# A change to a kernel

A Trainium2 kernel in Tile for eight cores. Each change is traced through the code before it is run; then its result is given, and at the end why.

## The inputs

From the reference program:

~~~python
kernel_name = 'mk_prb_d1_jaxref_r8_114a4e'
~~~

The reference program's inputs, by name, type and shape, before any split over the cores:

~~~text
L0_attn_x: bfloat16 [4, 512, 256]
L0_attn_wq: bfloat16 [256, 2048]
L0_attn_w_down: bfloat16 [256, 128]
L0_attn_w_up: bfloat16 [128, 4096]
L0_attn_wo: bfloat16 [2048, 256]
L0_ffn_gate_w: bfloat16 [8, 256]
L0_ffn_w1: bfloat16 [8, 256, 176]
L0_ffn_w2: bfloat16 [8, 176, 256]
L0_ffn_w3: bfloat16 [8, 256, 176]
L0_ffn_sw1: bfloat16 [256, 176]
L0_ffn_sw2: bfloat16 [176, 256]
L0_ffn_sw3: bfloat16 [256, 176]
~~~

## The kernel

This version passes the check below.

~~~python
import numpy as np
import ml_dtypes
import concourse.bass as bass
import concourse.tile as tile
from concourse import mybir
from concourse.masks import make_identity
from concourse.kernels.custom_comms.operand import get_peer_info
from concourse.libnrt import ArmIdentity
BF = mybir.dt.bfloat16
F32 = mybir.dt.float32
U32 = mybir.dt.uint32
ACTF = mybir.ActivationFunctionType
ALU = mybir.AluOpType
ET = mybir.EngineType
def input_shard_spec():
    return {
        "L0_attn_x": (("core_a", "core_b"), None, None),
        "L0_attn_wq": (None, "hbm"),
        "L0_attn_w_up": (None, "hbm"),
        "L0_attn_wo": ("hbm", None),
        "L0_ffn_w1": ("hbm", None, None),
        "L0_ffn_w3": ("hbm", None, None),
        "L0_ffn_w2": ("hbm", None, None),
        "L0_ffn_sw1": (None, "hbm"),
        "L0_ffn_sw3": (None, "hbm"),
        "L0_ffn_sw2": ("hbm", None),
    }
def rope_tables():
    inv = 1.0 / 10000.0 ** (np.arange(0, 128, 2, dtype=np.float32) / np.float32(128))
    ang = np.arange(512, dtype=np.float32)[:, None] * inv[None, :].astype(np.float32)
    cos = np.cos(ang).T
    sin = np.sin(ang).T
    cos = np.concatenate([cos, cos], 0).astype(ml_dtypes.bfloat16)
    sin = np.concatenate([sin, sin], 0).astype(ml_dtypes.bfloat16)
    return np.ascontiguousarray(np.stack([cos, sin], 1))
def kernel(tc, ins, outs):
    nc = tc.nc
    x = ins["L0_attn_x"]
    out = outs[0]
    pid = nc.vector.partition_id()
    cs_dram = nc.inline_tensor(rope_tables(), name="rope_cs")
    from contextlib import ExitStack
    with ExitStack() as st:
        cpool = st.enter_context(tc.sbuf_pool(name="const", bufs=1))
        wpool = st.enter_context(tc.sbuf_pool(name="weights", bufs=1))
        apool = st.enter_context(tc.sbuf_pool(name="acts", bufs=1))
        rpool = st.enter_context(tc.sbuf_pool(name="rope", bufs=2))
        ppool = st.enter_context(tc.sbuf_pool(name="probs", bufs=2))
        opool = st.enter_context(tc.sbuf_pool(name="onorm", bufs=3))
        psp = st.enter_context(tc.psum_pool(name="ps", bufs=8))
        def smt():
            return psp.tile([128, 512], F32, name="bank")
        x_sb = apool.tile([128, 4, 256], BF, name="x_sb")
        xv = x.rearrange("b (i p) d -> p (b i) d", p=128)
        nc.sync.dma_start(x_sb[:, 0:2, :], xv[:, 0:2, :])
        nc.scalar.dma_start(x_sb[:, 2:4, :], xv[:, 2:4, :])
        wd = wpool.tile([128, 2, 128], BF, name="wd")
        nc.sync.dma_start(wd[:], ins["L0_attn_w_down"].rearrange("(p k) c -> p k c", k=2))
        gw_sb = wpool.tile([8, 256], BF, name="gw_sb")
        nc.sync.dma_start(gw_sb[:], ins["L0_ffn_gate_w"][:, :])
        wup = wpool.tile([128, 8, 2, 128], BF, name="wup")
        nc.sync.dma_start(wup[:].rearrange("p h s c -> p (h s c)"), ins["L0_attn_w_up"][:, :])
        wq = wpool.tile([128, 2, 1024], BF, name="wq")
        nc.sync.dma_start(wq[:], ins["L0_attn_wq"].rearrange("(p k) c -> p k c", k=2))
        cs = wpool.tile([128, 2, 512], BF, name="cs")
        nc.sync.dma_start(cs[:], cs_dram[:, :, :])
        w1 = wpool.tile([128, 4, 2, 176], BF, name="w1")
        w3 = wpool.tile([128, 4, 2, 176], BF, name="w3")
        sw1 = wpool.tile([128, 2, 88], BF, name="sw1")
        sw3 = wpool.tile([128, 2, 88], BF, name="sw3")
        nc.sync.dma_start(w1[:], ins["L0_ffn_w1"].rearrange("e (p k) h -> p e k h", k=2))
        nc.sync.dma_start(w3[:], ins["L0_ffn_w3"].rearrange("e (p k) h -> p e k h", k=2))
        nc.sync.dma_start(sw1[:], ins["L0_ffn_sw1"].rearrange("(p k) h -> p k h", k=2))
        nc.sync.dma_start(sw3[:], ins["L0_ffn_sw3"].rearrange("(p k) h -> p k h", k=2))
        wo = wpool.tile([128, 8, 256], BF, name="wo")
        nc.sync.dma_start(wo[:], ins["L0_attn_wo"].rearrange("(h p) d -> p h d", p=128))
        w2 = wpool.tile([128, 7, 256], BF, name="w2")
        w2f = ins["L0_ffn_w2"].rearrange("e h d -> (e h) d")
        sw2 = ins["L0_ffn_sw2"]
        nc.sync.dma_start(w2[:, 0:5, :], w2f[0:640, :].rearrange("(j p) d -> p j d", p=128))
        nc.sync.dma_start(w2[0:64, 5, :], w2f[640:704, :])
        nc.sync.dma_start(w2[64:128, 5, :], sw2[0:64, :])
        nc.sync.dma_start(w2[0:24, 6, :], sw2[64:88, :])
        scr = cpool.tile([128, 2], F32, name="scr")
        nc.vector.memset(scr[:], 1.0)
        nc.scalar.activation(scr[:, 0:1], scr[:, 1:2], ACTF.Sqrt)
        ident = cpool.tile([128, 128], BF, name="ident")
        make_identity(nc, ident[:])
        warm = cpool.tile([128, 512], BF, name="warm")
        nc.gpsimd.memset(warm[:], 0.0)
        wps = smt()
        def warmup(n):
            for _ in range(n):
                nc.tensor.matmul(wps[:], lhsT=warm[:, 0:128], rhs=warm[:], start=True, stop=True)
        warmup(4)
        negm = cpool.tile([128, 896], F32, name="negm")
        nc.gpsimd.memset(negm[:], 0.0)
        nc.gpsimd.affine_select(negm[:], negm[:], pattern=[[-1, 896]], compare_op=ALU.is_ge, fill=-1e37, base=384, channel_multiplier=1)
        ones = cpool.tile([128, 128], BF, name="ones")
        nc.vector.memset(ones[:], 1.0)
        iota8 = cpool.tile([128, 8], F32, name="iota8")
        nc.gpsimd.iota(iota8[:], pattern=[[1, 8]], base=0, channel_multiplier=0, allow_small_or_imprecise_dtypes=True)
        iown = cpool.tile([128, 4], F32, name="iown")
        nc.vector.tensor_copy(iown[:], iota8[:, bass.ds((pid % 2) * 4, 4)])
        ckv1 = apool.tile([128, 4, 129], BF, name="ckv1")
        nc.vector.memset(ckv1[:, :, 128:129], 1.0)
        def tr_x(src, dst, eng):
            v = src[:].rearrange("p i (d k) -> p i k d", k=2)
            for h in range(2):
                ps = smt()
                pb = ps[:].bitcast(BF)[:, 0:512].rearrange("p (k t) -> p k t", k=2)
                for i in range(2):
                    for k in range(2):
                        nc.tensor.transpose(pb[:, k, i * 128 : (i + 1) * 128], v[:, 2 * h + i, k, :], ident[:])
                eng[h](dst[:, :, h * 256 : h * 256 + 256], pb)
        xT = apool.tile([128, 2, 512], BF, name="xT")
        tr_x(x_sb, xT, [nc.scalar.copy, nc.scalar.copy])
        warmup(4)
        stats = apool.tile([128, 4, 6], F32, name="stats")
        mv = apool.tile([128, 4, 2], F32, name="mv")
        for i in range(4):
            nc.vector.bn_stats(stats[:, i, :], x_sb[:, i, :])
            nc.vector.bn_aggr(mv[:, i, :], stats[:, i, :])
        vare = apool.tile([128, 4], F32, name="vare")
        nc.vector.tensor_scalar(vare[:], mv[:, :, 1], 1e-5, None, ALU.add)
        sd = apool.tile([128, 4], F32, name="sd")
        nc.scalar.activation(sd[:], vare[:], ACTF.Sqrt)
        rstd = apool.tile([128, 4], F32, name="rstd")
        nc.vector.reciprocal(rstd[:], sd[:])
        xn = apool.tile([128, 4, 256], BF, name="xn")
        for i in range(4):
            nc.vector.tensor_scalar(xn[:, i, :], x_sb[:, i, :], mv[:, i, 0:1], rstd[:, i : i + 1], ALU.subtract, ALU.mult)
        scr2 = cpool.tile([128, 1], F32, name="scr2")
        nc.scalar.activation(scr2[:], sd[:, 0:1], ACTF.Exp, scale=-1.0)
        xnT = apool.tile([128, 2, 512], BF, name="xnT")
        tr_x(xn, xnT, [nc.vector.tensor_copy, nc.vector.tensor_copy])
        gwT = apool.tile([128, 2, 8], BF, name="gwT")
        gps = smt()
        gpb = gps[:].bitcast(BF)[:, 0:16].rearrange("p (k e) -> p k e", k=2)
        gv = gw_sb[:].rearrange("e (d k) -> e k d", k=2)
        for k in range(2):
            nc.tensor.transpose(gpb[:, k, :], gv[:, k, :], ident[0:8, 0:8])
        nc.vector.tensor_copy(gwT[:], gpb)
        lps = smt()
        for k in range(2):
            nc.tensor.matmul(lps[:, 32:40], lhsT=ones[:], rhs=gwT[:, k, :], start=(k == 0), stop=(k == 1))
        for i in range(4):
            for k in range(2):
                nc.tensor.matmul(
                    lps[:, i * 8 : i * 8 + 8], lhsT=xT[:, k, i * 128 : (i + 1) * 128], rhs=gwT[:, k, :], start=(k == 0), stop=(k == 1)
                )
        mG = apool.tile([128, 4, 8], F32, name="mG")
        nc.vector.tensor_tensor(
            mG[:], lps[:, 32:40].unsqueeze(1).to_broadcast([128, 4, 8]), mv[:, :, 0:1].to_broadcast([128, 4, 8]), ALU.mult
        )
        lg = apool.tile([128, 4, 8], F32, name="lg")
        nc.vector.tensor_tensor(lg[:], lps[:, 0:32].rearrange("p (i e) -> p i e", e=8), mG[:], ALU.subtract)
        lg2 = apool.tile([128, 4, 8], F32, name="lg2")
        nc.vector.tensor_tensor(lg2[:], lg[:], rstd[:].unsqueeze(2).to_broadcast([128, 4, 8]), ALU.mult)
        eg = apool.tile([128, 4, 8], F32, name="eg")
        nc.scalar.activation(eg[:], lg2[:], ACTF.Exp, scale=-1.0)
        nc.vector.tensor_scalar(eg[:], eg[:], 1.0, None, ALU.add)
        sg = apool.tile([128, 4, 8], F32, name="sg")
        nc.vector.reciprocal(sg[:], eg[:])
        mx = apool.tile([128, 4, 8], F32, name="mx")
        mi = apool.tile([128, 4, 8], U32, name="mi")
        for i in range(4):
            nc.vector.max(mx[:, i, :], sg[:, i, :])
            nc.vector.max_index(mi[:, i, :], mx[:, i, :], sg[:, i, :])
        mif = apool.tile([128, 4, 2], F32, name="mif")
        nc.vector.tensor_copy(mif[:], mi[:, :, 0:2])
        den = apool.tile([128, 4], F32, name="den")
        nc.vector.scalar_tensor_tensor(den[:], mx[:, :, 0], 1e-20, mx[:, :, 1], ALU.add, ALU.add)
        rden = apool.tile([128, 4], F32, name="rden")
        nc.vector.reciprocal(rden[:], den[:])
        wts = apool.tile([128, 4, 2], F32, name="wts")
        nc.vector.scalar_tensor_tensor(
            wts[:], mx[:, :, 0:2], 1.25, rden[:].unsqueeze(2).to_broadcast([128, 4, 2]), ALU.mult, ALU.mult
        )
        eq = apool.tile([128, 4, 2, 4], F32, name="eq")
        nc.vector.tensor_tensor(
            eq[:], iown[:].unsqueeze(1).unsqueeze(1).to_broadcast([128, 4, 2, 4]), mif[:].unsqueeze(3).to_broadcast([128, 4, 2, 4]), ALU.is_equal
        )
        nc.vector.tensor_tensor(eq[:], eq[:], wts[:].unsqueeze(3).to_broadcast([128, 4, 2, 4]), ALU.mult)
        cown = apool.tile([128, 4, 4], F32, name="cown")
        nc.vector.tensor_tensor(cown[:], eq[:, :, 0, :], eq[:, :, 1, :], ALU.add)
        ckvT = apool.tile([128, 512], BF, name="ckvT")
        ps = smt()
        for k in range(2):
            nc.tensor.matmul(ps[:], lhsT=wd[:, k, :], rhs=xnT[:, k, :], start=(k == 0), stop=(k == 1))
        nc.scalar.copy(ckvT[:], ps[:])
        wk = wpool.tile([128, 4, 2, 2, 64], BF, name="wk")
        for s in range(2):
            nc.gpsimd.tensor_copy(wk[:, :, s], wup[:, :, 0, :].rearrange("p (g a) (c s) -> p g s a c", g=4, s=2)[:, :, s])
        wqv = wq[:].rearrange("p k (g c s) -> p k g s c", g=4, s=2)
        cos_b = cs[:, 0:1, :].to_broadcast([128, 2, 512])
        sin_b = cs[:, 1:2, :].to_broadcast([128, 2, 512])
        kr_all = apool.tile([128, 4, 2, 512], BF, name="kr_all")
        qr_all = apool.tile([128, 4, 2, 512], BF, name="qr_all")
        def rope(name, g, mm):
            raw = rpool.tile([128, 2, 512], BF, name=name + "raw", bufs=3)
            for h in range(2):
                ps = smt()
                mm(ps, h)
                nc.scalar.copy(raw[:, h, :], ps[:])
            A = rpool.tile([128, 2, 512], BF, name=name + "A")
            B = rpool.tile([128, 2, 512], BF, name=name + "B")
            nc.vector.tensor_tensor(A[:], raw[:], cos_b, ALU.mult)
            (nc.vector if g == 0 else nc.gpsimd).tensor_tensor(B[:], raw[:], sin_b, ALU.mult)
            rot = (kr_all if name == "k" else qr_all)[:, g]
            nc.vector.tensor_tensor(rot[:, 0, :], A[:, 0, :], B[:, 1, :], ALU.subtract)
            nc.vector.tensor_tensor(rot[:, 1, :], A[:, 1, :], B[:, 0, :], ALU.add)
            return rot
        def kproj(g):
            def mm(ps, h):
                nc.tensor.matmul(ps[:], lhsT=wk[:, g, h].rearrange("p a c -> p (a c)"), rhs=ckvT[:], start=True, stop=True)
            return rope("k", g, mm)
        def qproj(g):
            def mm(ps, h):
                for k in range(2):
                    nc.tensor.matmul(ps[:], lhsT=wqv[:, k, g, h, :], rhs=xnT[:, k, :], start=(k == 0), stop=(k == 1))
            return rope("q", g, mm)
        kr = [None] * 4
        qr = [None] * 4
        def proj(g):
            kr[g] = kproj(g)
            qr[g] = qproj(g)
        proj(0)
        ps = smt()
        for i in range(4):
            for k in range(2):
                nc.tensor.matmul(
                    ps[:, i * 128 : (i + 1) * 128], lhsT=xnT[:, k, i * 128 : (i + 1) * 128], rhs=wd[:, k, :], start=(k == 0), stop=(k == 1)
                )
        nc.scalar.copy(ckv1[:, :, 0:128], ps[:].rearrange("p (i c) -> p i c", c=128))
        gt = apool.tile([128, 4, 792], BF, name="gt")
        def moe_up(i, c):
            segs = (0, 1) if c == 0 else (2, 3)
            ts = slice(i * 128, (i + 1) * 128)
            hu = []
            for wt, swt in ((w1, sw1), (w3, sw3)):
                ps = smt()
                hu.append(ps)
                for k in range(2):
                    nc.tensor.matmul(
                        ps[:, 0:352].rearrange("p (e h) -> p e h", e=2),
                        lhsT=xnT[:, k, ts],
                        rhs=wt[:, segs[0] : segs[0] + 2, k, :],
                        start=(k == 0),
                        stop=(k == 1),
                    )
                if c == 1:
                    for k in range(2):
                        nc.tensor.matmul(ps[:, 352:440], lhsT=xnT[:, k, ts], rhs=swt[:, k, :], start=(k == 0), stop=(k == 1))
            hps, ups = hu
            width = 352 if c == 0 else 440
            th = opool.tile([128, 440], F32, name="th", bufs=2)
            nc.scalar.activation(th[:, 0:width], hps[:, 0:width], ACTF.Tanh, scale=0.5)
            sl = opool.tile([128, 440], BF, name="sl")
            nc.vector.scalar_tensor_tensor(sl[:, 0:width], th[:, 0:width], 1.0, hps[:, 0:width], ALU.add, ALU.mult)
            for n, e in enumerate(segs):
                nc.vector.scalar_tensor_tensor(
                    gt[:, i, e * 176 : e * 176 + 176],
                    ups[:, n * 176 : n * 176 + 176],
                    cown[:, i, e : e + 1],
                    sl[:, n * 176 : n * 176 + 176],
                    ALU.mult,
                    ALU.mult,
                )
            if c == 1:
                nc.vector.scalar_tensor_tensor(gt[:, i, 704:792], ups[:, 352:440], 0.5, sl[:, 352:440], ALU.mult, ALU.mult)
        gT = apool.tile([128, 7, 512], BF, name="gT")
        def gtr(m):
            w = 24 if m == 6 else 128
            ps = smt()
            pb = ps[:].bitcast(BF)[:, 0:512]
            for i in range(4):
                nc.tensor.transpose(pb[0:w, i * 128 : (i + 1) * 128], gt[:, i, m * 128 : m * 128 + w], ident[:])
            (nc.scalar.copy if m % 2 else nc.vector.tensor_copy)(gT[0:w, m, :], pb[0:w, :])
        wvT = wpool.tile([128, 8, 128], BF, name="wvT")
        wvo = wpool.tile([128, 8, 256], BF, name="wvo")
        def wvo_tr():
            ps = smt()
            pb = ps[:].bitcast(BF).rearrange("p (h l) -> p h l", h=8)
            for h in range(8):
                nc.tensor.transpose(pb[:, h, :], wup[:, h, 1, :], ident[:])
            nc.vector.tensor_copy(wvT[:], pb)
        def wvo_mm(g):
            ps = smt()
            pv = ps[:].rearrange("p (b d) -> p b d", d=256)
            for h in range(2):
                nc.tensor.matmul(pv[:, h, :], lhsT=wvT[:, g * 2 + h, :], rhs=wo[:, g * 2 + h, :], start=True, stop=True)
            nc.scalar.copy(wvo[:, g * 2 : g * 2 + 2, :], pv)
        oT = apool.tile([128, 8, 512], BF, name="oT")
        ri_all = apool.tile([128, 4, 4, 2], F32, name="ri_all")
        SCALE = 128.0 ** -0.5
        pts = [None] * 4
        POFF = [0, 512, 1024, 896]
        def scores(g):
            pt = ppool.tile([128, 2, 1280], BF, name="pt")
            pts[g] = pt
            for js in ((0,), (1, 3), (2,)):
                scs = [smt(), smt()]
                o0 = POFF[js[0]]
                n = 0
                for j in js:
                    w = 512 - 128 * j
                    for s in range(2):
                        for a in range(2):
                            pr = slice(a * 64, a * 64 + 64)
                            nc.tensor.matmul(
                                scs[a][:, n : n + w],
                                lhsT=kr[g][pr, s, j * 128 : (j + 1) * 128],
                                rhs=qr[g][pr, s, j * 128 : 512],
                                start=(s == 0),
                                stop=(s == 1),
                            )
                    n += w
                for a in range(2):
                    nc.scalar.activation(pt[:, a, o0 : o0 + n], scs[a][:, 0:n], ACTF.Exp, scale=SCALE)
                for j in js:
                    dg = pt[:, :, POFF[j] : POFF[j] + 128]
                    nc.gpsimd.affine_select(dg, dg, pattern=[[0, 2], [1, 128]], compare_op=ALU.is_ge, fill=0.0, base=0, channel_multiplier=-1)
        def attv(g, i):
            pt = pts[g]
            av = smt()
            for a in range(2):
                for j in range(i + 1):
                    c0 = POFF[j] + (i - j) * 128
                    nc.tensor.matmul(
                        av[:, a * 129 : a * 129 + 129],
                        lhsT=pt[:, a, c0 : c0 + 128],
                        rhs=ckv1[:, j, :],
                        start=(j == 0),
                        stop=(j == i),
                    )
            avv = av[:, 0:258].rearrange("p (a c) -> p a c", c=129)
            ri = ri_all[:, g, i, :]
            nc.vector.reciprocal(ri, avv[:, :, 128])
            on = opool.tile([128, 2, 128], BF, name="on")
            nc.vector.tensor_tensor(on[:], avv[:, :, 0:128], ri.unsqueeze(2).to_broadcast([128, 2, 128]), ALU.mult)
            ab = av[:].bitcast(BF)[:, 768:1024].rearrange("p (a t) -> p a t", a=2)
            for a in range(2):
                nc.tensor.transpose(ab[:, a, :], on[:, a, :], ident[:])
            nc.scalar.copy(oT[:, 2 * g : 2 * g + 2, i * 128 : (i + 1) * 128], ab)
        base = apool.tile([128, 4, 256], F32, name="base")
        part = apool.tile([128, 4, 256], BF, name="part")
        pos = [None] * 4
        def out_a(i):
            po = smt()
            pos[i] = po
            ts = slice(i * 128, (i + 1) * 128)
            for m in range(7):
                w = 24 if m == 6 else 128
                nc.tensor.matmul(po[:, 0:256], lhsT=gT[0:w, m, ts], rhs=w2[0:w, m, :], start=(m == 0), stop=(m == 6))
        def out_base(i):
            nc.vector.scalar_tensor_tensor(base[:, i, :], x_sb[:, i, :], 0.5, pos[i][:, 0:256], ALU.mult, ALU.add)
        def out_b(i):
            po = smt()
            ts = slice(i * 128, (i + 1) * 128)
            for h in range(8):
                nc.tensor.matmul(po[:, 0:256], lhsT=oT[:, h, ts], rhs=wvo[:, h, :], start=(h == 0), stop=(h == 7))
            nc.vector.tensor_tensor(part[:, i, :], base[:, i, :], po[:, 0:256], ALU.add)
        def safe_attention():
            with tc.For_i(0, 4) as g:
                with tc.For_i(0, 4) as i:
                    ql = opool.tile([128, 2, 128], BF, name="ql")
                    nc.vector.tensor_copy(ql[:], qr_all[:, bass.ds(g, 1), :, bass.ds(i * 128, 128)].rearrange("p o s t -> p (o s) t"))
                    kl = opool.tile([128, 2, 512], BF, name="kl")
                    nc.vector.tensor_copy(kl[:], kr_all[:, bass.ds(g, 1), :, :].rearrange("p o s t -> p (o s) t"))
                    for a in range(2):
                        pr = slice(a * 64, a * 64 + 64)
                        sc = smt()
                        for s in range(2):
                            nc.tensor.matmul(
                                sc[:],
                                lhsT=ql[pr, s, :],
                                rhs=kl[pr, s, :],
                                start=(s == 0),
                                stop=(s == 1),
                            )
                        sf = rpool.tile([128, 512], F32, name="sf")
                        nc.vector.tensor_tensor(sf[:], sc[:], negm[:, bass.ds(384 - i * 128, 512)], ALU.add)
                        nm = opool.tile([128, 1], F32, name="nm")
                        nc.vector.reduce_max(nm[:], sf[:], axis=mybir.AxisListType.X)
                        nc.vector.tensor_scalar(nm[:], nm[:], -SCALE, None, ALU.mult)
                        pf = opool.tile([128, 512], BF, name="pf")
                        nc.scalar.activation(pf[:], sf[:], ACTF.Exp, bias=nm[:], scale=SCALE)
                        tp = smt()
                        tb = tp[:].bitcast(BF)
                        for j in range(4):
                            nc.tensor.transpose(tb[:, j * 128 : (j + 1) * 128], pf[:, j * 128 : (j + 1) * 128], ident[:])
                        pT = opool.tile([128, 512], BF, name="pT")
                        nc.vector.tensor_copy(pT[:], tb[:, 0:512])
                        av = smt()
                        for j in range(4):
                            nc.tensor.matmul(
                                av[:, 0:129], lhsT=pT[:, j * 128 : (j + 1) * 128], rhs=ckv1[:, j, :], start=(j == 0), stop=(j == 3)
                            )
                        rs = opool.tile([128, 1], F32, name="rs")
                        nc.vector.reciprocal(rs[:], av[:, 128:129])
                        o1 = opool.tile([128, 128], BF, name="o1")
                        nc.vector.tensor_scalar(o1[:], av[:, 0:128], rs[:], None, ALU.mult)
                        ot = smt()
                        ob = ot[:].bitcast(BF)[:, 0:128]
                        nc.tensor.transpose(ob, o1[:], ident[:])
                        nc.vector.tensor_copy(oT[:, bass.ds(g * 2 + a, 1), bass.ds(i * 128, 128)].rearrange("p o t -> p (o t)"), ob)
        moe_up(0, 0)
        moe_up(0, 1)
        proj(1)
        scores(0)
        moe_up(1, 0)
        moe_up(1, 1)
        proj(2)
        wvo_tr()
        scores(1)
        for i in range(4):
            attv(0, i)
        moe_up(2, 0)
        moe_up(2, 1)
        proj(3)
        for p in range(4):
            wvo_mm(p)
        scores(2)
        for i in range(4):
            attv(1, i)
        moe_up(3, 0)
        moe_up(3, 1)
        scores(3)
        for i in range(4):
            gtr(i)
            attv(2, i)
        for i in range(4):
            attv(3, i)
        rif = ri_all[:].rearrange("p a b c -> p (a b c)")
        rcl = apool.tile([128, 32], F32, name="rcl")
        nc.vector.tensor_scalar(rcl[:], rif, 1e-25, 1e25, ALU.max, ALU.min)
        bad = apool.tile([128, 32], BF, name="bad")
        nc.vector.tensor_tensor(bad[:], rcl[:], rif, ALU.not_equal)
        bps = smt()
        nc.tensor.matmul(bps[0:1, 0:32], lhsT=ones[:, 0:1], rhs=bad[:], start=True, stop=True)
        flag = apool.tile([1, 1], mybir.dt.int32, name="flag")
        nc.vector.reduce_max(flag[:], bps[0:1, 0:32], axis=mybir.AxisListType.X)
        for m in range(4, 7):
            gtr(m)
        for i in range(4):
            out_a(i)
        unsafe = nc.values_load(flag[0:1, 0:1], min_val=0, max_val=128)
        with tc.If(unsafe > 0):
            safe_attention()
        for i in range(4):
            out_base(i)
        for i in range(4):
            out_b(i)
        recv = apool.tile([128, 8, 1024], BF, name="recv")
        fin = apool.tile([128, 4, 4, 256], BF, name="fin")
        outv = out.rearrange("b (i p) d -> p i b d", p=128)
        with tc.collective(replica_groups=[list(range(8))], shared_outs=[recv[:]], sems=4) as cc:
            sems = cc.sems
            by_logical = {ArmIdentity(k, n=128).logical: ArmIdentity(k, n=128) for k in range(128)}
            for arm in tc.SwitchCoreId([ET.Pool, ET.DVE, ET.SP], n=128):
                r = arm.logical % 8
                home = arm.logical - r
                if r == 0:
                    total = 0
                    for q in range(1, 8):
                        total += get_peer_info(by_logical[home + q].pa, arm.pa).peer_dma_mask.bit_count()
                    cc.wait_entry_barrier(synchronizes=[recv[:]])
                    rv = recv[:].rearrange("p (b s) c -> p s b c", s=2)
                    for i in range(4):
                        cs_ = slice(i * 256, i * 256 + 256)
                        cc.wait_inc(sems[i], total, acquire=[recv[:, :, cs_]])
                        nc.vector.tensor_tensor(fin[:, i, 0, :], part[:, i, :], recv[:, 1, cs_], ALU.add)
                        nc.vector.tensor_tensor(fin[:, i, 1:4, :], rv[:, 0, 1:4, cs_], rv[:, 1, 1:4, cs_], ALU.add)
                        nc.sync.dma_start(outv[:, i], fin[:, i])
                else:
                    to = get_peer_info(arm.pa, by_logical[home].pa)
                    for i in range(4):
                        cc.remote_dma(
                            recv[:, r, i * 256 : i * 256 + 256],
                            part[:, i, :],
                            remote_sem=sems[i],
                            pid=to.peer_pid,
                            routing_id=to.peer_routing_id,
                            dma_engine_mask=to.peer_dma_mask,
                        )
~~~

## The check

Each version is built for the chip and then run in the instruction-level simulator with its race detector on. The run must end, and the outputs must be finite and agree with the reference within bounds. A version can fail by a data race, a semaphore race, a deadlock, NaN or inf, wrong values, a read of memory that it has not written, or a refusal by the build. The simulator fills memory that was never written with NaN and refuses most reads of bytes that still belong to an earlier tile. Tile gives a tile its slot at its first write; tiles of one tag take their slots in the order in which the code first writes them, while other ready work may be reordered; a deadlock over slots is found when the kernel is built. The race detector takes semaphore waits and drains, with what follows from them, as order. Queue order serves between TensorE's matmuls and transposes, except in the row-tile case below; on another engine it does not order a compute instruction's write after an earlier compute instruction's read, whatever the distance. It also counts as data races, when nothing orders them, two engines on one PSUM bank and 32-partition quadrant, reads included; two matmuls from different row tiles of one tiling mode into one bank and quadrant; and two Pool instructions in which different Q7 cores both read or both write the same 16 partitions, the cores being counted from each operand's start partition. A wait on an engine's compute instruction covers its earlier compute instructions. Most reads of SBUF or PSUM bytes last written under another tensor's name are refused, padding included.

## Change 1, to the kernel above

~~~diff
--- before.py
+++ after.py
@@ -276,7 +276,7 @@
             pb = ps[:].bitcast(BF)[:, 0:512]
             for i in range(4):
                 nc.tensor.transpose(pb[0:w, i * 128 : (i + 1) * 128], gt[:, i, m * 128 : m * 128 + w], ident[:])
-            (nc.scalar.copy if m % 2 else nc.vector.tensor_copy)(gT[0:w, m, :], pb[0:w, :])
+            (nc.scalar.copy if m % 2 or m > 3 else nc.vector.tensor_copy)(gT[0:w, m, :], pb[0:w, :])
         wvT = wpool.tile([128, 8, 128], BF, name="wvT")
         wvo = wpool.tile([128, 8, 256], BF, name="wvo")
         def wvo_tr():
@@ -368,9 +368,10 @@
                     nc.vector.tensor_copy(ql[:], qr_all[:, bass.ds(g, 1), :, bass.ds(i * 128, 128)].rearrange("p o s t -> p (o s) t"))
                     kl = opool.tile([128, 2, 512], BF, name="kl")
                     nc.vector.tensor_copy(kl[:], kr_all[:, bass.ds(g, 1), :, :].rearrange("p o s t -> p (o s) t"))
+                    sc = smt()
+                    av = smt()
                     for a in range(2):
                         pr = slice(a * 64, a * 64 + 64)
-                        sc = smt()
                         for s in range(2):
                             nc.tensor.matmul(
                                 sc[:],
@@ -386,13 +387,11 @@
                         nc.vector.tensor_scalar(nm[:], nm[:], -SCALE, None, ALU.mult)
                         pf = opool.tile([128, 512], BF, name="pf")
                         nc.scalar.activation(pf[:], sf[:], ACTF.Exp, bias=nm[:], scale=SCALE)
-                        tp = smt()
-                        tb = tp[:].bitcast(BF)
+                        tb = sc[:].bitcast(BF)
                         for j in range(4):
                             nc.tensor.transpose(tb[:, j * 128 : (j + 1) * 128], pf[:, j * 128 : (j + 1) * 128], ident[:])
                         pT = opool.tile([128, 512], BF, name="pT")
                         nc.vector.tensor_copy(pT[:], tb[:, 0:512])
-                        av = smt()
                         for j in range(4):
                             nc.tensor.matmul(
                                 av[:, 0:129], lhsT=pT[:, j * 128 : (j + 1) * 128], rhs=ckv1[:, j, :], start=(j == 0), stop=(j == 3)
@@ -401,8 +400,7 @@
                         nc.vector.reciprocal(rs[:], av[:, 128:129])
                         o1 = opool.tile([128, 128], BF, name="o1")
                         nc.vector.tensor_scalar(o1[:], av[:, 0:128], rs[:], None, ALU.mult)
-                        ot = smt()
-                        ob = ot[:].bitcast(BF)[:, 0:128]
+                        ob = av[:].bitcast(BF)[:, 768:896]
                         nc.tensor.transpose(ob, o1[:], ident[:])
                         nc.vector.tensor_copy(oT[:, bass.ds(g * 2 + a, 1), bass.ds(i * 128, 128)].rearrange("p o t -> p (o t)"), ob)
         moe_up(0, 0)
@@ -445,13 +443,14 @@
             gtr(m)
         for i in range(4):
             out_a(i)
-        unsafe = nc.values_load(flag[0:1, 0:1], min_val=0, max_val=128)
-        with tc.If(unsafe > 0):
-            safe_attention()
-        for i in range(4):
-            out_base(i)
-        for i in range(4):
-            out_b(i)
+        with tc.manual_schedule(engines={ET.DVE}):
+            unsafe = nc.values_load(flag[0:1, 0:1], min_val=0, max_val=128)
+            with tc.If(unsafe > 0):
+                safe_attention()
+            for i in range(4):
+                out_base(i)
+            for i in range(4):
+                out_b(i)
         recv = apool.tile([128, 8, 1024], BF, name="recv")
         fin = apool.tile([128, 4, 4, 256], BF, name="fin")
         outv = out.rearrange("b (i p) d -> p i b d", p=128)
~~~

### Trace

1. The hunks, in order.
 - `gtr`: the copy of `pb` into `gT[0:w, m, :]` goes to ScalarE for m = 4 and m = 6 as well. The bank and the `gT` region are unchanged.
 - `safe_attention`, top: `sc = smt()` and `av = smt()` move from the `a` loop to the body of the `i` loop, so there are two tiles of tag `bank` per trip.
 - `safe_attention`, transposes: `tp` goes away and `tb` becomes a bf16 view of `sc`.
 - `safe_attention`, end: `ot` goes away and `ob` becomes bf16 columns 768:896 of `av`.
 - Tail: `values_load`, the `If`, `out_base` and `out_b` are wrapped in `tc.manual_schedule(engines={ET.DVE})`. Their text order is the same.

2. `gtr` on ScalarE. The deciding line is `(nc.scalar.copy if m % 2 or m > 3 else nc.vector.tensor_copy)(gT[0:w, m, :], pb[0:w, :])`. For m = 0..3 the engines are V, S, V, S as before, and m = 4, 5, 6 are S, S, S. The source is bf16 in PSUM. The Trainium skill's PSUM page lets ScalarE read any dtype at a multiple of its element size, and the narrow-write rule concerns PSUM outputs, while `gT` is in SBUF.

   For m = 6, w = 24: partitions 0:24 are written, and `out_a` reads `gT[0:w, m, ts]` with the same w. The four transposes fill `pb[0:w, 0:512]`, so nothing unwritten is read. Each transposed row run is 128 bf16, even and starting on a word. The bank is released by the ScalarE copy instead of a VectorE one. No fault in this hunk.

3. Slots inside the loop. `smt()` itself takes no bank; the first write does. On each trip `sc` is first written by the score matmul of a = 0 and `av` later by the a = 0 value matmul, which is the order of their calls. Held from outside are the four `pos` banks, written by `out_a(0..3)` and read only by `out_base` after the `If`. `bps` is last read by `reduce_max(flag...)`, and the `gtr` banks by their copies, all before. So 4 + 2 = 6 of 8 banks are in use. The old body drew eight tiles a trip from what was left. Bank demand falls.

4. Question: does the shared `sc` let two row tiles meet in one bank? For a = 0, `pr` is 0:64, so the matmuls use the row tile at row 0; for a = 1, `pr` is 64:128, the row tile at row 64. Both write `sc[:]`, all 2048 bytes on all four quadrants. Queue order does not serve between different row tiles of one tiling mode in one bank and quadrant, so a wait or an explicit drain must separate them.

   Chain for a = 0: score matmuls s = 0, 1; VectorE `tensor_tensor(sf[:], sc[:], ...)`; `nm`; ScalarE `pf`; four transposes into `tb`; VectorE `tensor_copy(pT[:], tb[:, 0:512])`. The first a = 1 matmul overwrites bytes 0..1023, which that copy reads, so Tile places a wait on the copy. The copy itself waited for the transposes, which followed `pf`, which followed `sf`, which waited for the a = 0 matmuls. The two row tiles are therefore separated by semaphores. The `sf` add of a = 1 in turn waits for its own matmuls, so VectorE and TensorE never hold the bank together.

5. Question: do the transposes land in `sc` while it is still being read? The transposes write bytes 0..1023. They need `pf`, which needs `sf` and `nm`, so the VectorE read of `sc` is done. Then `pT` reads exactly `tb[:, 0:512]`, all four blocks of 128 written, under the same tile. A bf16 transpose clears the bank's `has_written` bits, but a = 1 begins with `start=(s == 0)`, which clears and overwrites anyway, and s = 1 then adds. No sum is open across the transposes. Values for a = 1 are sound.

6. Question: does `ob` in `av` collide in bytes, bits or banks? `av[:, 0:129]` is bytes 0..515; `ob` is bytes 1536..1791. Disjoint. The transpose of `o1` comes after `reciprocal(rs[:], av[:, 128:129])` and the `o1` multiply, since it reads `o1`, so the four-matmul sum is finished (j = 3) and its readers are done when the bits are cleared.

   After it, VectorE copies `ob` to `oT`. At a = 1 the value matmul writes `av[:, 0:129]` in the same bank, with no byte overlap with `ob`. Two things order it: Tile serializes two engines on one bank within a tensor, and the matmul also reads the a = 1 `pT`, written by VectorE after the `ob` copy when VectorE follows text order. A wait on that copy covers the earlier `ob` read. j = 0 has `start=True`, so stale bits do not matter. The last trip (g = 3, i = 3, a = 1) ends with the `ob` copy, after which both banks are released.

7. The manual block. The lines of `manual_schedule` itself are left out; by its name and argument it keeps the VectorE stream as written while semaphores still come from the tracked dependencies. VectorE order as written: load of `flag`, the `If` body, `base` 0..3, then `part` 0..3. Is there a cycle? `flag` is made by a `reduce_max` before the block. `out_base(i)` needs `pos[i]`, from `out_a`, which needs `gT` 0..6; none of these needs a VectorE instruction inside the block. With hunk 1, `gtr(4)` and `gtr(6)` copies are not even on VectorE.

   `out_b(0..3)` take four banks at most beside the four `pos`, making 8 of 8. Even if TensorE runs all 32 matmuls before any base is formed, nothing further asks for a bank, and bases 0..3 need no new bank. `part[i]` then waits only for `out_b(i)`. No cycle appears.

8. Does order against the `If` survive? `out_b` reads `oT`, which the `If` may write, and stands after it in text. `ri_all`, `negm`, `qr_all` and `kr_all` have all their writers before the block. `base[:, i, :]` is written before `part` reads it. The collective reads `part` after the block as before; no remote semaphore or count changes: `total` and the `sems[i]` lines are untouched.

9. Remaining operands. VectorE adds take one PSUM input each (`pos[i]` in `out_base`, `po` in `out_b`), `negm` being in SBUF, so the limit of one PSUM tensor input holds. `pool.tile` names are unchanged, and SBUF does not grow.

10. Weighing. No step leaves an open race or a slot cycle. The riskiest new access is the a = 1 score matmul into `sc` from the other row tile, closed by the wait on `tensor_copy(pT[:], tb[:, 0:512])`. The remaining doubt is how the builder handles a dynamic `If` with nested loops under a manual VectorE order, which the printed lines do not show. The forecast is a pass.

Verdict before the run: it passes the check (chance of passing: 77 in 100).

### Result

The version passed the check.

## Why change 1 passed

A near version deadlocked:

~~~text
concourse.bass_interp.DeadlockException: Deadlock detected!
Tile bank_1009 (needed by I-980, BassTileConditionalBlock from kernel.py::450) is waiting for a slot of tag 'bank' (without tag= or offset=, a tile's tag is its name) of pool 'ps' (bufs=8); only 4 of that tag's slots are held (by bank_932, bank_940, bank_948, bank_956), but this control-flow block can't start until as many are free as its body uses.
If the tiles on a line above must be live at the same time, raise bufs= for their tag or give some of them another tag.
[cut]
~~~

From that version to this one:

~~~diff
--- before.py
+++ after.py
@@ -369,7 +369,8 @@
                     kl = opool.tile([128, 2, 512], BF, name="kl")
                     nc.vector.tensor_copy(kl[:], kr_all[:, bass.ds(g, 1), :, :].rearrange("p o s t -> p (o s) t"))
+                    sc = smt()
+                    av = smt()
                     for a in range(2):
                         pr = slice(a * 64, a * 64 + 64)
-                        sc = smt()
                         for s in range(2):
                             nc.tensor.matmul(
@@ -387,11 +388,9 @@
                         pf = opool.tile([128, 512], BF, name="pf")
                         nc.scalar.activation(pf[:], sf[:], ACTF.Exp, bias=nm[:], scale=SCALE)
-                        tp = smt()
-                        tb = tp[:].bitcast(BF)
+                        tb = sc[:].bitcast(BF)
                         for j in range(4):
                             nc.tensor.transpose(tb[:, j * 128 : (j + 1) * 128], pf[:, j * 128 : (j + 1) * 128], ident[:])
                         pT = opool.tile([128, 512], BF, name="pT")
                         nc.vector.tensor_copy(pT[:], tb[:, 0:512])
-                        av = smt()
                         for j in range(4):
                             nc.tensor.matmul(
@@ -402,6 +401,5 @@
                         o1 = opool.tile([128, 128], BF, name="o1")
                         nc.vector.tensor_scalar(o1[:], av[:, 0:128], rs[:], None, ALU.mult)
-                        ot = smt()
-                        ob = ot[:].bitcast(BF)[:, 0:128]
+                        ob = av[:].bitcast(BF)[:, 768:896]
                         nc.tensor.transpose(ob, o1[:], ident[:])
                         nc.vector.tensor_copy(oT[:, bass.ds(g * 2 + a, 1), bass.ds(i * 128, 128)].rearrange("p o t -> p (o t)"), ob)
~~~

It could most easily have broken at slots of tag `bank`. `with tc.manual_schedule(engines={ET.DVE}):`, by its name (its body is not printed), keeps VectorE in text order, so `out_base(i)`, the last reader of `pos[i]`, stays behind the `If`. The four banks of `out_a` are then held when the block wants to start, leaving 4 of 8.

The near version's message gives the rule: "this control-flow block can't start until as many are free as its body uses". Its body called `smt()` for `sc`, `tp`, `av` and `ot` in each of two `a` trips, eight tiles. The message shows four slots held, and the four free were too few. The holders are likely the `pos` tiles; the message names only `bank_932` and three others. Release needed `out_base`, which waited behind the block: a cycle.

Here `sc = smt()` and `av = smt()` stand before the `a` loop, and `tb` and `ob` are views of them, so the body has two tiles: 4 + 2 = 6 of 8. In the original kernel the eight-tile body passed likely because `out_base`, which reads nothing that the `If` writes, could be scheduled before it and free `pos`.

Reuse stays ordered: `tensor_copy(pT[:], tb[:, 0:512])` must finish before the second score matmul overwrites `sc`.

On a chip. No chip run of this version is shown, and a pass in the simulator leaves that open.

The trace in hindsight. The forecast was right. Step 3 decided it: four `pos` banks held, two tiles in the body, 4 + 2 = 6 of 8; the count of eight for the old body is also right. What is missing is the rule: steps 3 and 7 place `out_base` after the `If`, but neither says that a block needs its slots free before it starts, so step 7's search for a cycle skips the one that the near version met. Step 7 rests on the left-out body of `manual_schedule`, and says so. The pass settles step 10's doubt about a dynamic `If` under a manual VectorE order for the build; the printed result does not show whether the run took the `If`.

To carry over. When a manual engine order pins the readers that free PSUM slots behind a control-flow block, add the slots still held to those that the block's body uses and compare the sum with `bufs`.
